# Softmax-feature linear attention followed by a ternary-weight gated feed-forward layer

A Trainium2 kernel in raw Bass for eight cores, and a series of changes to it. Each change is traced through the code, then its result is given.

The kernel builds one instruction list per engine in `Program`, where each `Token` is a semaphore and the count it must reach, and `run` turns listed tokens into waits. A loop over 32 row tiles normalizes x, forms K and V on TensorE and accumulates the K-V products in PSUM, while weight chunks pass through `stage` and are cast to bf16. The gate, up and down weights pass in units of 2048 columns through the slots of `wst`. A first pass takes the sum of absolute values on ScalarE, and a second pass scales on GpSimd and writes Sign values as fp8 through `unit_dst`. A second loop over 16 row tiles then runs `pe_half` and `pe_down` on those fp8 weights, and the results leave by DMA.

## The inputs

The reference program's inputs, by name, type and shape, before any split over the cores:

~~~text
L0_attn_hidden_states: float32 [4, 4096, 1024]
L0_attn_Wq: float32 [1024, 1024]
L0_attn_bq: float32 [1024]
L0_attn_Wk: float32 [1024, 1024]
L0_attn_bk: float32 [1024]
L0_attn_Wv: float32 [1024, 1024]
L0_attn_bv: float32 [1024]
L0_attn_Wfq: float32 [1024, 1024]
L0_attn_bfq: float32 [1024]
L0_attn_Wfk: float32 [1024, 1024]
L0_attn_bfk: float32 [1024]
L0_ffn_w_gate: float32 [4096, 1024]
L0_ffn_w_up: float32 [4096, 1024]
L0_ffn_w_down: float32 [1024, 4096]
~~~

## The kernel

This version passes the check below. Parts that the changes do not touch are left out, as marked.

~~~python
import numpy as np
import ml_dtypes
import concourse.bass as bass
import concourse.mybir as mybir
from concourse.bass_utils import run_bass_kernel_spmd
from contextlib import ExitStack
F32 = mybir.dt.float32
F16 = mybir.dt.float16
BF16 = mybir.dt.bfloat16
I32 = mybir.dt.int32
F8 = mybir.dt.float8e4
AX = mybir.AxisListType.X
ALU = mybir.AluOpType
ACTF = mybir.ActivationFunctionType
bfd = ml_dtypes.bfloat16
D = 1024
CH = D // 128
DI = 4096
NPAIR = 8
PSTR = 130
EPS = 1e-5
TQ = 16
TKV = 32
NQ = TQ * 128
ROUND32 = 12582912.0
ROUND16 = 1536.0
DEFER = 5
NE = 8
NWST = 4
NWF = 3
NP1 = 10
LAG = 3
NXF = 6
class Token:
    def __init__(self, name):
        self.name = name
        self.sem = None
        self.val = None
class Program:
    COUNT = {"tensor": "cPE", "vector": "cDV", "scalar": "cAC",
             "gpsimd": "cGP"}
    def __init__(self):
        self.lists = {"tensor": [], "vector": [], "scalar": [], "sync": [],
                      "gpsimd": []}
        self.tokens = {}
        self.count = {}
    def at(self, *name):
        if name not in self.tokens:
            self.tokens[name] = Token(name)
        return self.tokens[name]
    def put(self, eng, fn, after=(), done=None, sem=None):
        by = 16 if sem else 1
        sem = sem or (self.COUNT[eng] if done else None)
        if sem:
            self.count[sem] = self.count.get(sem, 0) + by
        if done:
            tok = self.at(*done)
            assert tok.val is None, done
            tok.sem, tok.val = sem, self.count[sem]
        self.lists[eng].append((fn, tuple(a for a in after if a), sem, by))
    def run(self, eng, e, sems):
        seen = {}
        for fn, after, sem, by in self.lists[eng]:
            need = {}
            for tok in after:
                assert tok.val is not None, tok.name
                if tok.val > seen.get(tok.sem, 0):
                    need[tok.sem] = max(need.get(tok.sem, 0), tok.val)
            seen.update(need)
            need = list(need.items())
            for s, v in need[:-1]:
                e.wait_ge(sems[s], v)
            inst = fn(e)
            if need:
                inst.wait_op(sems[need[-1][0]], need[-1][1], "sem-ge")
            if sem:
                inst.then_inc(sems[sem], by)
def build_nc():
    nc = bass.Bass("TRN2", target_bir_lowering=False,
                   dynamic_dma_scratch_size=1024)
    P = Program()
    at = P.at
    def ext(name, shape, dt=F32):
        return nc.dram_tensor(name, shape, dt, kind="ExternalInput")
    x_own, x_oth = ext("x_own", [NQ, D]), ext("x_oth", [NQ, D])
    w_in = {n: ext(n, [D, D]) for n in ("wk", "wfkT", "wvT", "wq", "wfqT")}
    bk8, bq8 = ext("bk8", [128, CH]), ext("bq8", [128, CH])
    b_in = {n: ext(n, [D]) for n in ("bfk", "bfq", "bv")}
    wg_in, wu_in = ext("wgT", [D, DI]), ext("wuT", [D, DI])
    wd_in = ext("wdT", [DI, D])
    id_b, id_h = ext("id_b", [128, 128], BF16), ext("id_h", [128, 128], F16)
    y_out = nc.dram_tensor("y", [NQ, D], F32, kind="ExternalOutput")
    s_eq = nc.dram_tensor("s_eq", [TQ * D, 128], BF16, kind="Internal")
    s_hq = nc.dram_tensor("s_hq", [2 * DI, 128], BF16, kind="Internal")
    top = [1152]
    def region(size):
        top[0] += size
        assert top[0] <= 229344, top[0]
        return top[0] - size
    def sb(name, n, dt, off):
        return nc.alloc_sbuf_tensor_at(name, [128, n], dt, offset=off)
    rSM = region(4096)
    rWG, rWU, rWC = region(32768), region(32768), region(32768)
    rWV, rXR, rLG = region(16384), region(16384), region(8192)
    rXT, rXH, rVS = region(16384), region(6144), region(4160)
    rBB, rKV, rTM = region(8192), region(2112), region(4096)
    rBV, rEL, rWS = region(4096), region(2048), region(8192 * NWST)
    rHQ = region(4096)
    identb = sb("identb", 128, BF16, rSM)
    identh = sb("identh", 128, F16, rSM + 256)
    ones = sb("ones", 128, F32, rSM + 512)
    b8 = sb("b8", 2 * CH, F32, rSM + 1024)
    cst = sb("cst", 8, F32, rSM + 1088)
    absc = sb("absc", 48, F32, rSM + 1152)
    msum = sb("msum", 16, F32, rSM + 1344)
    bnst = sb("bnst", 4 * 12, F32, rSM + 1408)
    mv = sb("mv", 4 * 2, F32, rSM + 1600)
    rr = sb("rr", 4, F32, rSM + 1632)
    nm = sb("nm", 8, F32, rSM + 1664)
    zk = sb("zk", 2, F32, rSM + 1696)
    rz = sb("rz", 2, F32, rSM + 1728)
    ks = sb("ks", 8, F32, rSM + 1760)
    rden = sb("rden", 16, F32, rSM + 1792)
    bn2 = sb("bn2", 12, F32, rSM + 1856)
    mv2 = sb("mv2", 2, F32, rSM + 1920)
    l2 = sb("l2", 16, F32, rSM + 1952)
    hmx = sb("hmx", 8, F32, rSM + 2016)
    hsc = sb("hsc", 32, F32, rSM + 2176)
    nw = sb("nw", 2, F32, rSM + 2112)
    lnv = sb("lnv", 4, F32, rSM + 2144)
    wnat = sb("wnat", CH * D, BF16, rWG)
    wfT = sb("wfT", CH * D, BF16, rWG + 16384)
    wg8 = sb("wg8", CH * DI, F8, rWG)
    stage = sb("stage", 8 * D, F32, rWU)
    wu8 = sb("wu8", CH * DI, F8, rWU)
    wcq = sb("wcq", CH * D, BF16, rWC)
    wck = sb("wck", CH * D, BF16, rWC + 16384)
    wd8 = sb("wd8", 32 * D, F8, rWC)
    wv = sb("wv", CH * D, BF16, rWV)
    vra = sb("vra", 4 * D, F32, rWC)
    vrb = sb("vrb", 4 * D, F32, rWS)
    hmid = sb("hmid", DI, F32, rWV)
    xr = sb("xr", 4 * D, F32, rXR)
    lg = sb("lg", 2 * D, F32, rLG)
    hqs = sb("hqs", DI, BF16, rLG)
    xTs = [sb(f"xT{k}", D, BF16, o) for k, o in enumerate(
        [rXT, rXT + 2048, rXT + 4096, rXT + 6144, rXT + 8192, rXT + 10240,
         rHQ, rHQ + 2048])]
    eqs = [sb(f"eq{k}", D, BF16, o) for k, o in enumerate(
        [rHQ, rXT + 10240, rXT + 12288, rXT + 14336, rHQ + 2048])]
    NEQ = len(eqs)
    brep = sb("brep", 2 * CH * 128, BF16, rXT + 12288)
    silu = sb("silu", 2 * 512, F32, rXT + 8192)
    hqTa = sb("hqTa", DI, BF16, rXT)
    hqTb = sb("hqTb", DI, BF16, rBB)
    hqTc = sb("hqTc", 2 * D, BF16, rXT + 12288)
    hqTd = sb("hqTd", 2 * D, BF16, rHQ)
    xh = sb("xh", D, BF16, rXH)
    ek = sb("ek", 2 * D, BF16, rXH + 2048)
    aqT = sb("aqT", 2 * D, BF16, rXH)
    aq16 = sb("aq16", D, F16, rXH + 4096)
    vst = sb("vst", 2 * NPAIR * PSTR, BF16, rVS)
    eld = [sb("eld0", D, BF16, rEL), sb("eld1", D, BF16, rVS)]
    bkc = sb("bkc", D, F32, rBB)
    bqc = sb("bqc", D, F32, rBB + 4096)
    kvs = sb("kvs", NPAIR * PSTR, BF16, rKV)
    bvb = sb("bvb", D, F32, rBV)
    tmp = sb("tmp", D, F32, rTM)
    wst = sb("wst", NWST * 2048, F32, rWS)
    xr2 = sb("xr2", 2 * D, F32, rWS + 8192 * (NWST - 1))
    def hqT_at(t, c):
        if t % 3 < 2:
            b = (hqTa, hqTb)[t % 3]
        else:
            b, c = (hqTc, hqTd)[c // 16], c % 16
        return b, c * 128
    def xf(t, a=0, b=D):
        s = t % NXF
        r = xr if s < 4 else xr2
        s = s % 4
        return r[:, s * D + a:s * D + b]
    def xT_of(i):
        return xTs[i if i < NE else (i - NE) % 5]
    def vraw(i):
        return (vra if i < 4 else vrb)[:, (i % 4) * D:(i % 4 + 1) * D]
    sems = {}
    st = ExitStack()
    ps = st.enter_context(nc.psum_tensor("ps", [128, 4096], F32))
    AB = [ps[:, 0:1024], ps[:, 1024:2048]]
    G = [ps[:, 0:512], ps[:, 512:1024]]
    U = [ps[:, 1024:1536], ps[:, 1536:2048]]
    T = ps[:, 2048:2560]
    Tb, Th = T.bitcast(BF16), T.bitcast(F16)
    KB = [ps[:, 2560:3072], ps[:, 3072:3584], ps[:, 3584:4096]]
    def pe(fn, after=(), done=None):
        P.put("tensor", fn, after, done)
    def dv(fn, after=(), done=None):
        P.put("vector", fn, after, done)
    def ac(fn, after=(), done=None):
        P.put("scalar", fn, after, done)
    def gp(fn, after=(), done=None):
        P.put("gpsimd", fn, after, done)
    def sp(sem, out, in_, after=(), done=None):
        P.put("sync", lambda e: e.dma_start(out, in_), after, done, sem)
    def spt(sem, out, in_, after=(), done=None):
        P.put("sync", lambda e: e.dma_start(out, in_, transpose=True), after,
              done, sem)
    def acd(sem, out, in_, after=(), done=None):
        P.put("scalar", lambda e: e.dma_start(out, in_), after, done, sem)
    chunks = []
    wnat3 = wnat[...].rearrange("p (j d) -> p j d", d=D)
    def rows(name, j, dst):
        return (name, j, w_in[name].ap()[j * 128:(j + 1) * 128, :],
                lambda s: s, dst[:, j * D:(j + 1) * D])
    def block(b, h):
        return ("wk", 2 * b + h,
                w_in["wk"].ap()[h * 512:(h + 1) * 512,
                                b * 256:(b + 1) * 256]
                .rearrange("(j p) c -> p j c", p=128),
                lambda s: s.rearrange("p (j c) -> p j c", c=256),
                wnat3[:, 4 * h:4 * h + 4, b * 256:(b + 1) * 256])
    chunks += [rows("wvT", j, wv) for j in range(CH)]
    chunks += [rows("wfkT", j, wfT) for j in range(CH)]
    chunks += [block(b, h) for b in range(4) for h in range(2)]
    for j in range(CH):
        chunks += [rows("wq", j, wnat), rows("wfqT", j, wfT)]
    NV = 24
    chunk_id = {(c[0], c[1]): n for n, c in enumerate(chunks)}
    def cast_of(name, j):
        return at("cast", chunk_id[name, j])
    def slot_of(n):
        return stage[:, (n % 8) * D:(n % 8 + 1) * D]
    def load_chunk(n):
        name, j, src, view, _ = chunks[n]
        sp(f"dS{n % 8}", view(slot_of(n)), src,
           [at("cast", n - 8) if n >= 8 else None], ("chunk", n))
    def on_dve(n):
        return n >= 8 and (n % 2 == 0 if n < NV else n % 4 != 3)
    def cast_chunk(n, engs="va"):
        name, j, _, view, o_ = chunks[n]
        if ("v" if on_dve(n) else "a") not in engs:
            return
        i_ = view(slot_of(n))
        after = [at("chunk", n)]
        if n >= NV:
            after.append(at("BK"))
        if on_dve(n):
            dv(lambda e: e.tensor_copy(o_, i_), after, ("cast", n))
        else:
            ac(lambda e: e.activation(o_, i_, ACTF.Copy, bias=0.0, scale=1.0),
               after, ("cast", n))
    WI = [wg_in, wu_in, wd_in]
    def unit_src(w, u):
        if w < 2:
            c, h = u // 2, u % 2
            return WI[w].ap()[c * 128:(c + 1) * 128, h * 2048:(h + 1) * 2048]
        return wd_in.ap()[u * 256:(u + 1) * 256, :].rearrange(
            "(c p) i -> p c i", p=128)
    def unit_dst(w, u):
        return (wg8, wu8, wd8)[w][:, u * 2048:(u + 1) * 2048]
    units = [(1, w, u) for w in range(2) for u in range(16)]
    own = [(2, w, u) for w in range(2) for u in range(16)]
    for u in range(NP1):
        own[4 * u + 3:4 * u + 3] = [(1, 2, u)]
    units += own
    NA = len(units)
    units += [(1, 2, u) for u in range(NP1, 16)] + [(2, 2, u) for u in range(16)]
    unit_id = {k: n for n, k in enumerate(units)}
    cq_slot = {5 + m: m for m in range(9)}
    slot_len = [4 + (4 if i >= NE else 0) +
                (4 if i in cq_slot or TQ <= i < TKV - DEFER else 0)
                for i in range(TKV - 2)]
    slot_units = {i: [] for i in range(TKV)}
    for n in range(NA):
        want = sum(slot_len[:3]) + (n + 1) * sum(slot_len[3:]) / NA
        slot_units[next(i for i in range(TKV - 2) if sum(
            slot_len[:i + 1]) >= want - 1e-6)].append(n)
    unit_slot = {n: i for i, l in slot_units.items() for n in l}
    NB = len([n for n in range(NA) if unit_slot[n] < NE])
    wslot_of = [2 + n % 2 if n < NB else (n - NB) % NWST if n < NA else
                (n - NA) % NWF for n in range(len(units))]
    before = {}
    for n, s in enumerate(wslot_of):
        earlier = [m for m in range(n) if wslot_of[m] == s]
        before[n] = (at("unit", earlier[-1]) if earlier else
                     at("VE", 2 * s + 5) if s < 2 else None)
    last_x = max(m for m in range(len(units)) if wslot_of[m] == NWST - 1)
    def wslot(n):
        s = wslot_of[n]
        return wst[:, s * 2048:(s + 1) * 2048]
    def unit_load(n, put=None):
        ps_, w, u = units[n]
        dst = wslot(n)
        if w == 2:
            dst = dst.rearrange("p (c i) -> p c i", i=D)
        (put or sp)(f"dW{wslot_of[n]}", dst, unit_src(w, u), [before[n]],
                    ("wld", n))
    def unit_gp(n):
        ps_, w, u = units[n]
        if ps_ == 2:
            b = wslot(n)
            gp(lambda e: e.tensor_scalar(
                b, b, msum[:, 4 + w:5 + w], ROUND32, op0=ALU.mult,
                op1=ALU.add), [at("wld", n), at("scale", w)], ("usc", n))
    def unit_ac(n):
        ps_, w, u = units[n]
        b = wslot(n)
        if ps_ == 1:
            k = 16 * w + u
            ac(lambda e: e.activation(
                b, b, ACTF.Abs, bias=0.0, scale=1.0,
                accum_out=absc[:, k:k + 1]), [at("wld", n)], ("unit", n))
        else:
            o = unit_dst(w, u)
            after = [at("usc", n)]
            if w == 0 and u == 0:
                after += [at("CQ", 8)]
            if w == 1 and u == 0:
                after += [at("cast", len(chunks) - 1),
                          at("cast", len(chunks) - 2)]
            if w == 2 and u == 0:
                after += [at("Q", TQ - 1)]
            ac(lambda e: e.activation(
                o, b, ACTF.Sign, bias=cst[:, 1:2], scale=1.0,
                saturate=False), after, ("unit", n))
    def mean_dv1(w):
        dv(lambda e: e.reduce_sum(msum[:, w:w + 1],
                                  absc[:, 16 * w:16 * w + 16], axis=AX),
           [at("unit", unit_id[1, w, 15])], ("msum", w))
    def mean_pe(w, tfree):
        pe(lambda e: e.matmul(T[:, 0:1], ones[...], msum[:, w:w + 1],
                              start=True, stop=True),
           [at("msum", w), tfree], ("MN", w))
    def mean_dv2(w):
        dv(lambda e: e.tensor_scalar(
            msum[:, 12 + w:13 + w], T[:, 0:1], 1.0 / (D * DI), EPS,
            op0=ALU.mult, op1=ALU.max), [at("MN", w)], ("mean", w))
        dv(lambda e: e.reciprocal(msum[:, 4 + w:5 + w],
                                  msum[:, 12 + w:13 + w]),
           [at("mean", w)], ("scale", w))
        f = 1.0 / 127.0 if w < 2 else 1.0
        dv(lambda e: e.tensor_scalar(
            msum[:, 8 + w:9 + w], msum[:, 12 + w:13 + w], f, None,
            op0=ALU.mult), [at("mean", w)], ("deq", w))
    ffn_units = {}
    n1 = NA
    for t, at_oc in enumerate([(1, 2, 3, 4, 5, 6), (3, 4, 6, 7),
                               (2, 3, 4, 5, 6, 7), (2, 3, 4, 5, 6, 7)]):
        ffn_units[t] = {oc: n1 + k for k, oc in enumerate(at_oc)}
        n1 += len(at_oc)
    assert n1 == len(units)
    mean_at = {unit_slot[unit_id[1, w, 15]] + 1: w for w in range(2)}
    def xsrc(i):
        t, src = (i, x_oth) if i < TQ else (i - TQ, x_own)
        return src.ap()[t * 128:(t + 1) * 128, :]
    slot_q = {i: i - TQ for i in range(TQ, TKV - DEFER)}
    late_q = list(range(TQ - DEFER, TQ))
    item_no = [0]
    bank_free = [at("VR", 0), at("VR", 1)]
    item_bank = {}
    def item(key, lhs, rhs, after, done, freed, bank=None):
        b = item_no[0] % 2 if bank is None else bank
        item_no[0] += 1
        item_bank[key] = b
        for h in range(2):
            for c in range(CH):
                l_, r_ = lhs(c), rhs(c, h)
                pe(lambda e, h=h, c=c, l_=l_, r_=r_: e.matmul(
                    AB[b][:, 512 * h:512 * h + 512], l_, r_,
                    start=(c == 0), stop=(c == CH - 1)),
                   (list(after) + [bank_free[b]])
                   if h == 0 and c == 0 else (),
                   done if h == 1 and c == CH - 1 else None)
        bank_free[b] = freed
    def w_rhs(w):
        return lambda c, h: w[:, c * D + 512 * h:c * D + 512 * h + 512]
    def x_lhs(i):
        x = xT_of(i)
        return lambda c: x[:, c * 128:c * 128 + 128]
    def bank4(i):
        return ps[:, 1024 * i:1024 * i + 512].bitcast(BF16)
    def pe_xt4(i):
        for c in range(CH):
            pe(lambda e, c=c: e.transpose(
                bank4(i)[:, c * 128:(c + 1) * 128],
                xh[:, c * 128:(c + 1) * 128], identb[...]),
               [at("XH", i), at("ids")] if c == 0 else (),
               ("XT", i) if c == CH - 1 else None)
    def pe_v4(i, j):
        for h in range(2):
            pe(lambda e, h=h: e.matmul(
                ps[:, 1024 * i + 512 * h:1024 * i + 512 * h + 512],
                xT_of(i)[:, j * 128:j * 128 + 128],
                wv[:, j * D + 512 * h:j * D + 512 * h + 512],
                start=(j == 0), stop=(j == CH - 1)),
               [at("XTe", i), cast_of("wvT", j)] if h == 0 else (),
               ("V", i) if h == 1 and j == CH - 1 else None)
    x_in = [9.9, 12.9, 16.3, 21.1]
    w_in_at = [9.8, 11.4, 14.6, 16.2, 19.4, 21.0, 22.6, 24.2]
    order4 = [(x_in[i] - 1.4, i, -1) for i in range(4)]
    order4 += [(max(x_in[i], w_in_at[j]), i, j) for i in range(4)
               for j in range(CH)]
    for _, i, j in sorted(order4):
# ... lines 404 to 407 left out
    def brep_lhs(k):
        return lambda c: brep[:, k * D + c * 128:k * D + c * 128 + 128]
    t_free = [at("VR", 2)]
    def pe_xt(i):
        for c in range(CH):
            pe(lambda e, c=c: e.transpose(
                Tb[:, c * 128:(c + 1) * 128], xh[:, c * 128:(c + 1) * 128],
                identb[...]),
               [at("XH", i), at("ids"), t_free[0]] if c == 0 else (),
               ("XT", i) if c == CH - 1 else None)
        t_free[0] = at("XTe", i)
    def pe_kv(i):
        s = i % 2
        for pr in range(NPAIR):
            o = KB[pr // 3][:, PSTR * (pr % 3):PSTR * (pr % 3) + 129]
            pe(lambda e, pr=pr, o=o: e.matmul(
                o, ek[:, s * D + pr * 128:s * D + pr * 128 + 128],
                vst[:, s * 1040 + pr * PSTR:s * 1040 + pr * PSTR + 129],
                start=(i == 0 and pr % 3 == 0),
                stop=(i == TKV - 1 and pr in (2, 5, 7))),
               [at("VC", i), at("VR", 2), at("VR", 3)] if pr == 0 else (),
               ("KV", i) if pr == NPAIR - 1 else None)
    def pe_k(i):
        item(("K", i), x_lhs(i), w_rhs(wck),
             [at("XTe", i), at("CKe", 7), at("CKe", 6)], ("K", i),
             at("TK", i))
    def pe_v(i):
        item(("V", i), x_lhs(i), w_rhs(wv),
             [at("XTe", i)], ("V", i), at("VR" if i < NE else "VC", i))
    def pe_q(t, bank=None):
        item(("Q", t), x_lhs(TQ + t), w_rhs(wcq), [at("CQe", 7)], ("Q", t),
             at("TQ", t), bank)
    def pe_cq(m):
        if m < 8:
            item(("CQ", m), lambda c: wnat[:, c * D + m * 128:
                                           c * D + m * 128 + 128],
                 w_rhs(wfT), [cast_of("wq", 7), cast_of("wfqT", 7)],
                 ("CQ", m), at("CQe", m))
        else:
            item(("CQ", 8), brep_lhs(1), w_rhs(wfT), [at("brep", 1)],
                 ("CQ", 8), at("CQe", 8))
    pe_xt(4)
    for i in range(4, NE):
# ... lines 451 to 463 left out
    for i in range(TKV):
# ... lines 465 to 473 left out
        if i == TKV - 1:
            pe_q(late_q[0])
        elif i:
            pe_k(i + 1)
        pe_kv(i)
# ... lines 479 to 481 left out
    def pe_ctx(t, part, bank, free):
        prs = range(3 * part, min(3 * part + 3, NPAIR))
        for k, pr in enumerate(prs):
            pe(lambda e, k=k, pr=pr: e.matmul(
                bank[:, PSTR * k:PSTR * k + PSTR],
                eld[t % 2][:, pr * 128:pr * 128 + 128],
                kvs[:, pr * PSTR:pr * PSTR + PSTR],
                start=(k == 0), stop=(pr in (2, 5, 7))),
               [at("eld", t), at("kvs", 0), at("kvs", 2), free]
               if k == 0 else (),
               ("ctx", t, part) if pr in (2, 5, 7) else None)
    def pe_at(t):
        for c in range(CH):
            pe(lambda e, c=c: e.transpose(
                Th[:, c * 128:(c + 1) * 128], aq16[:, c * 128:(c + 1) * 128],
                identh[...]),
               [at("aq16", t), t_free[0]] if c == 0 else (),
               ("AT", t) if c == CH - 1 else None)
        t_free[0] = at("aqT", t)
    def pe_down(t, h):
        for c in range(32):
            b, o = hqT_at(t, c)
            pe(lambda e, c=c, b=b, o=o: e.matmul(
                KB[1 + h], b[:, o:o + 128],
                wd8[:, c * D + 512 * h:c * D + 512 * h + 512],
                start=(c == 0), stop=(c == 31)),
               [at("hqT", t, c // 16), at("unit", unit_id[2, 2, c // 2]),
                at("y", t - 1, h) if t else at("cm", LAG, 1 + h)],
               ("down", t, h) if c == 31 else None)
    for p in range(3):
        pe_ctx(0, p, KB[p], None)
    pe_q(late_q[2])
    pe_q(late_q[3], 0)
    pe_q(late_q[4], 1)
    pe_at(0)
    gfree = {0: [at("TQ", late_q[3])], 1: [at("TQ", late_q[3])]}
    ufree = {0: [at("TQ", late_q[4])], 1: [at("TQ", late_q[4])]}
    def pe_half(t, oc, out, w8, after, done):
        a = aqT[:, (t % 2) * D:(t % 2 + 1) * D]
        for c in range(CH):
            pe(lambda e, c=c: e.matmul(
                out, a[:, c * 128:c * 128 + 128],
                w8[:, c * DI + 512 * oc:c * DI + 512 * oc + 512],
                start=(c == 0), stop=(c == CH - 1)),
               after if c == 0 else (), done if c == CH - 1 else None)
    WL = unit_id[2, 1, 15]
    def ctx_bank(t, part):
        return KB[part] if t <= LAG else (KB[0], T, KB[0])[part]
    for t in range(TQ):
        for oc in range(8):
            b = oc % 2
            pe_half(t, oc, G[b], wg8,
                    gfree[b] + [at("aqT", t), at("unit", WL)], ("G", t, oc))
            pe_half(t, oc, U[b], wu8, ufree[b], ("U", t, oc))
            gfree[b], ufree[b] = [at("silu", t, oc)], [at("h", t, oc)]
            if t == 1 and oc == 2:
                mean_pe(2, t_free[0])
                t_free[0] = at("mean", 2)
            if t + 1 < TQ and oc == 0:
                pe_ctx(t + 1, 0, ctx_bank(t + 1, 0), at("cm", t, 2))
                if t + 1 <= LAG:
                    pe_ctx(t + 1, 1, KB[1], None)
                    pe_ctx(t + 1, 2, KB[2], None)
                else:
                    pe_ctx(t + 1, 1, T, t_free[0])
                    t_free[0] = at("cm", t + 1, 1)
            if LAG < t + 1 < TQ and oc == 1:
                pe_ctx(t + 1, 2, KB[0], at("cm", t + 1, 0))
            if t + 1 < TQ and oc == 6:
                pe_at(t + 1)
        if t >= LAG:
            pe_down(t - LAG, 0)
            pe_down(t - LAG, 1)
    for t in range(TQ - LAG, TQ):
        pe_down(t, 0)
        pe_down(t, 1)
    def load_x(i):
        s = i % 4
        sp(f"dX{s}", xr[:, s * D:(s + 1) * D], xsrc(i),
           [at("XH", i - 4) if i >= 4 else None], ("x", i))
    def load_bias(n, dst, done):
        sp("dC" + n, dst[...], b_in[n].ap().rearrange("(a d) -> a d", a=1)
           .broadcast_to([128, D]), (), done)
    sp("dC0", identb[...], id_b.ap())
    load_x(0)
    load_x(1)
# ... lines 568 to 572 left out
    load_x(3)
    sp("dC0", identh[...], id_h.ap(), (), ("ids",))
    for n in range(4, 8):
        load_chunk(n)
    for i in range(4, NE):
        load_x(i)
    sp("dC2", b8[:, 0:CH], bk8.ap())
    sp("dC2", b8[:, CH:2 * CH], bq8.ap(), (), ("b8",))
    for n in range(8, NV):
        load_chunk(n)
# ... lines 583 to 585 left out
    def load_xf(t):
        if t < 4:
            free = at("XH", TKV - 4 + t)
        elif t < NXF:
            free = at("unit", last_x)
        else:
            free = at("yst", t - NXF)
        s = t % NXF
        sp(f"dX{s}" if s < 4 else f"dF{s}", xf(t), xsrc(TQ + t), [free],
           ("x2in", t))
    for i in range(TKV):
# ... lines 597 to 602 left out
        if 4 <= i < TKV - 4:
            load_x(i + 4)
        elif i >= TKV - 4:
            load_xf(i + 4 - TKV)
        for n in slot_units[i]:
            unit_load(n)
    def load_eld(t):
        free = (at("ctx", t - 2, 2) if t >= 2 else
                (at("KV", TKV - 1) if t == 1 else None))
        spt(f"dL{t % 2}", eld[t % 2][...], s_eq.ap()[t * D:(t + 1) * D, :],
            [at("eqs", t), free], ("eld", t))
    def store_y(t):
        sp(f"dY{t % NXF}", y_out.ap()[t * 128:(t + 1) * 128, :], xf(t),
           [at("y", t, 0), at("y", t, 1)], ("yst", t))
    def hq_out(t):
        for h in range(2):
            move_hq(t, h)
    def hq_back(t):
        for h in range(2):
            load_hq(t, h)
    def move_hq(t, h):
        r = s_hq.ap()[(t % 2) * DI + 2048 * h:(t % 2) * DI + 2048 * h + 2048, :]
        sp(f"dH{h}", r.rearrange("(c n) k -> n c k", n=128),
           hqs[:, 2048 * h:2048 * h + 2048].rearrange(
               "p (c k) -> p c k", k=128),
           [at("hq", t, 2 * h), at("hq", t, 2 * h + 1),
            at("hqT", t - 2, h) if t >= 2 else None], ("hst", t, h))
    def load_hq(t, h):
        r = s_hq.ap()[(t % 2) * DI + 2048 * h:(t % 2) * DI + 2048 * h + 2048, :]
        b, o = hqT_at(t, 16 * h)
        spt(f"dG{h}", b[:, o:o + 2048], r,
            [at("hst", t, h), at("down", t - 3, 1) if t >= 3 else None,
             at("Q", TQ - 1), at("EQ", TQ - 2)] +
            [at("eqs", TQ - 1 - k) for k in range(NEQ)], ("hqT", t, h))
    load_eld(0)
    for n in range(NA, NA + NWF):
        unit_load(n)
    load_eld(1)
# ... lines 641 to 658 left out
    def dv_stats(i):
        s = i % 4
        x = xr[:, s * D:(s + 1) * D]
        for h in range(2):
            dv(lambda e, h=h: e.bn_stats(
                bnst[:, s * 12 + 6 * h:s * 12 + 6 * h + 6],
                x[:, 512 * h:512 * h + 512]), [at("x", i)], ("bn", i, h))
        dv(lambda e: e.bn_aggr(mv[:, 2 * s:2 * s + 2],
                               bnst[:, s * 12:s * 12 + 12]),
           [at("bn", i, 0), at("bn", i, 1)], ("mv", i))
    def ac_r(i):
        s = i % 4
        ac(lambda e: e.activation(
            lnv[:, s:s + 1], mv[:, 2 * s + 1:2 * s + 2], ACTF.Ln,
            bias=cst[:, 0:1], scale=1.0), [at("mv", i), at("memset")],
           ("lnv", i))
        ac(lambda e: e.activation(
            rr[:, s:s + 1], lnv[:, s:s + 1], ACTF.Exp, bias=0.0,
            scale=-0.5), [at("lnv", i)], ("r", i))
    def dv_xh(i):
        s = i % 4
        dv(lambda e: e.tensor_scalar(
            xh[...], xr[:, s * D:(s + 1) * D], mv[:, 2 * s:2 * s + 1],
            rr[:, s:s + 1], op0=ALU.subtract, op1=ALU.mult),
           [at("r", i), at("XT", i - 1) if i else None], ("XH", i))
    def dv_xte(i):
        b = bank4(i) if i < 4 else Tb
        dv(lambda e: e.tensor_copy(xT_of(i)[...], b),
           [at("XT", i)], ("XTe", i))
    def dv_logits(key, o, bias, after, done):
        b = AB[item_bank[key]]
        dv(lambda e: e.tensor_tensor(o, b, bias[...], op=ALU.add),
           after, done)
    def dv_max(o, col, after, done):
        dv(lambda e: e.reduce_max(nm[:, col:col + 1], o, axis=AX,
                                  negate=True), after, done)
    def dv_tk(i):
        o = lg[:, 0:D]
        dv_logits(("K", i), o, bkc,
                  [at("K", i), at("BKe"), at("EK", i - 1) if i else None],
                  ("TK", i))
        dv_max(o, i % 2, [at("TK", i)], ("MK", i))
# ... lines 701 to 707 left out
    def dv_tq(t):
        o, free = lq_at[t]
        dv_logits(("Q", t), o, bqc, [at("Q", t), at("CQe", 8)] + free,
                  ("TQ", t))
    def dv_mq(t):
        dv_max(lq_at[t][0], 2 + t % 6,
               [at("TQ", t), at("EQ", t - 6) if t >= 6 else None],
               ("MQ", t))
    def dv_rz(i):
        s = i % 2
        dv(lambda e: e.reciprocal(rz[:, s:s + 1], zk[:, s:s + 1]),
           [at("EK", i)], ("rz", i))
    def dv_cqe(m):
        b = AB[item_bank[("CQ", m)]]
        if m < 8:
            dv(lambda e: e.tensor_copy(wcq[:, m * D:(m + 1) * D], b),
               [at("CQ", m), at("VE", m // 2)], ("CQe", m))
        else:
            dv(lambda e: e.tensor_tensor(bqc[...], bqc[...], b, op=ALU.add),
               [at("CQ", m), at("bfq")], ("CQe", m))
    def dv_brep(k):
        dv(lambda e: e.tensor_copy(
            brep[:, k * D:(k + 1) * D].rearrange("p (c m) -> p c m", m=128),
            b8[:, k * CH:(k + 1) * CH].rearrange("p (c m) -> p c m", m=1)
            .broadcast_to([128, CH, 128])), [at("b8")], ("brep", k))
    def evac(put, o, i_, after, done):
        if put == "v":
            dv(lambda e: e.tensor_copy(o, i_), after, done)
        else:
            ac(lambda e: e.activation(o, i_, ACTF.Copy, bias=0.0, scale=1.0),
               after, done)
    def v_raw(i):
        b = (ps[:, 1024 * i:1024 * i + 1024] if i < 4 else
             AB[item_bank[("V", i)]])
        evac("v" if i == 2 else "a", vraw(i), b, [at("V", i)], ("VR", i))
    def cke(m):
        evac("v" if m % 2 == 0 else "a", wck[:, m * D:(m + 1) * D],
             AB[item_bank[("CK", m)]], [at("CK", m)], ("CKe", m))
    def dv_in(i):
        dv_stats(i)
        ac_r(i)
        dv_xh(i)
# ... lines 750 to 788 left out
    dv(lambda e: e.tensor_tensor(bkc[...], bkc[...], AB[item_bank["BK"]],
                                 op=ALU.add),
       [at("BK"), at("bfk")], ("BKe",))
    dv_tk(0)
# ... lines 793 to 815 left out
    def kvs_evac(put, name):
        banks = (0,) if name == 0 else (1, 2)
        for b in banks:
# ... lines 819 to 822 left out
            for h in range(2):
# ... lines 824 to 826 left out
                put(kv[p0:p0 + 64, :, 128 + h:129 + h],
                    pv[p0:p0 + 64, :, 128:129],
                    ("kvs", b) if h and b in (0, 2) else None)
    kvs_evac(lambda o, i_, done: dv(
        lambda e: e.tensor_copy(o, i_), [at("KV", TKV - 1)], done), 0)
    dv_mq(late_q[0])
    dv_tq(late_q[1])
    def dv_ctx(t, part, bank):
# ... lines 835 to 842 left out
        dv(lambda e: e.tensor_tensor(
# ... lines 844 to 847 left out
           [at("rden", t, part)], ("cm", t, part))
        dv(lambda e: e.tensor_tensor(x2, x2, o, op=ALU.add),
           [at("cm", t, part), at("xb", t)], ("x2", t, part))
    def rsqrt(y, t):
        v, q = nw[:, 0:1], nw[:, 1:2]
        dv(lambda e: e.tensor_scalar(v, mv2[:, 1:2], EPS, None, op0=ALU.add),
           [at("mv2", t)], ("nw", t, 0))
        dv(lambda e: e.tensor_scalar(
            q.bitcast(I32), v.bitcast(I32), 1, None,
            op0=ALU.logical_shift_right), [at("nw", t, 0)], ("nw", t, 1))
        dv(lambda e: e.tensor_scalar(
            y.bitcast(I32), q.bitcast(I32), -1.0, float(0x5f3759df),
            op0=ALU.mult, op1=ALU.add), [at("nw", t, 1)], ("nw", t, 2))
        for k in range(3):
            dv(lambda e: e.scalar_tensor_tensor(
                q, y, v, y, op0=ALU.mult, op1=ALU.mult),
               [at("nw", t, 3 * k + 2)], ("nw", t, 3 * k + 3))
            dv(lambda e: e.tensor_scalar(
                q, q, -0.5, 1.5, op0=ALU.mult, op1=ALU.add),
               [at("nw", t, 3 * k + 3)], ("nw", t, 3 * k + 4))
            dv(lambda e: e.tensor_tensor(y, y, q, op=ALU.mult),
               [at("nw", t, 3 * k + 4)],
               ("nw", t, 3 * k + 5) if k < 2 else ("r2", t))
    def dv_ln2a(t):
        x2 = xf(t)
        xall = [at("x2", t, p) for p in range(3)]
        for h in range(2):
            dv(lambda e, h=h: e.bn_stats(
                bn2[:, 6 * h:6 * h + 6], x2[:, 512 * h:512 * h + 512]),
               xall, ("bn2", t, h))
        dv(lambda e: e.bn_aggr(mv2[...], bn2[...]),
           [at("bn2", t, 0), at("bn2", t, 1)], ("mv2", t))
        dv(lambda e: e.tensor_scalar(
            tmp[...], x2, mv2[:, 0:1], None, op0=ALU.subtract),
           [at("mv2", t), at("aq16", t - 1) if t else None], ("xc", t))
    def dv_ln2b(t):
        if t:
            s = 8 * (t % 2)
            rsqrt(l2[:, s:s + 1], t)
    def dv_ln2c(t):
        s = 8 * (t % 2)
        dv(lambda e: e.tensor_reduce(
            l2[:, s + 1:s + 2], tmp[...], axis=AX, op=ALU.max,
            apply_absolute_value=True), [at("xc", t)], ("mx2", t))
        dv(lambda e: e.tensor_scalar(
            l2[:, s + 2:s + 3], l2[:, s + 1:s + 2], l2[:, s:s + 1], EPS,
            op0=ALU.mult, op1=ALU.max), [at("mx2", t), at("r2", t)],
           ("mxr", t))
        dv(lambda e: e.reciprocal(l2[:, s + 3:s + 4], l2[:, s + 2:s + 3]),
# ... lines 897 to 905 left out
    def ac_aq(t):
        s = 8 * (t % 2)
        ac(lambda e: e.activation(
            aq16[...], tmp[...], ACTF.Copy, bias=ROUND16,
            scale=l2[:, s + 4:s + 5]),
           [at("f2", t), at("AT", t - 1) if t else None], ("aq16", t))
    def dv_aqt(t):
        s = t % 2
        dv(lambda e: e.tensor_scalar(
            aqT[:, s * D:(s + 1) * D], Th, -ROUND16, None, op0=ALU.add),
           [at("AT", t)], ("aqT", t))
    for p in range(3):
# ... lines 918 to 928 left out
    def dv_y(t, h):
        x2 = xf(t, 512 * h, 512 * h + 512)
        if h == 0:
            d = 8 * (t % 4)
            dv(lambda e: e.tensor_scalar(
                hsc[:, d + 3:d + 4], hsc[:, d + 1:d + 2], msum[:, 10:11],
                None, op0=ALU.mult), [at("hc", t), at("deq", 2)],
               ("dsc", t))
        dv(lambda e: e.scalar_tensor_tensor(
            x2, KB[1 + h], hsc[:, 8 * (t % 4) + 3:8 * (t % 4) + 4], x2,
            op0=ALU.mult, op1=ALU.add),
           [at("down", t, h), at("dsc", t)], ("y", t, h))
    def dv_h(t, oc):
# ... lines 942 to 950 left out
        if oc % 2:
            dv(lambda e: e.tensor_reduce(
                hmx[:, s2 + k:s2 + k + 1], hmid[:, D * k:D * k + D],
                axis=AX, op=ALU.max, apply_absolute_value=True),
               [at("h", t, oc), at("h", t, oc - 1)], ("hmx", t, k))
    def dv_hscale(t):
        s, s2 = 8 * (t % 4), 4 * (t % 2)
        dv(lambda e: e.tensor_reduce(hsc[:, s:s + 1], hmx[:, s2:s2 + 4],
                                     axis=AX, op=ALU.max),
           [at("hmx", t, 3)], ("hm", t))
        dv(lambda e: e.tensor_scalar(
            hsc[:, s + 1:s + 2], hsc[:, s:s + 1], EPS, 1.0 / 127.0,
            op0=ALU.max, op1=ALU.mult), [at("hm", t)], ("hc", t))
        dv(lambda e: e.reciprocal(hsc[:, s + 2:s + 3], hsc[:, s + 1:s + 2]),
           [at("hc", t)], ("hs", t))
    for t in range(TQ):
        for oc in range(8):
            dv_h(t, oc)
            if t == 1 and oc == 1:
                mean_dv1(2)
                mean_dv2(2)
# ... lines 972 to 992 left out
    def ac_ek(i):
        ac(lambda e: e.activation(
            ek[:, (i % 2) * D:(i % 2 + 1) * D], lg[:, 0:D], ACTF.Exp,
            bias=nm[:, i % 2:i % 2 + 1], scale=1.0,
            accum_out=zk[:, i % 2:i % 2 + 1]),
           [at("MK", i), at("KV", i - 2) if i >= 2 else None], ("EK", i))
    def ac_ve(i):
        s = i % 2
        b = vraw(i) if i < NE else AB[item_bank[("V", i)]]
        ac(lambda e: e.activation(
            vst[:, s * 1040:(s + 1) * 1040]
            .rearrange("p (c k) -> p c k", k=PSTR)[:, :, 0:128],
            b.rearrange("p (c k) -> p c k", k=128), ACTF.Copy, bias=0.0,
            scale=rz[:, s:s + 1]),
           [at("VR" if i < NE else "V", i), at("rz", i),
# ... lines 1008 to 1015 left out
    def ac_eq(t):
        k = t % NEQ
        ac(lambda e: e.activation(
            eqs[k][...], lq_at[t][0], ACTF.Exp,
            bias=nm[:, 2 + t % 6:3 + t % 6], scale=1.0),
           [at("MQ", t), at("eqs", t - NEQ) if t >= NEQ else at("CQ", 8)],
           ("EQ", t))
        acd(f"dE{k}", s_eq.ap()[t * D:(t + 1) * D, :].rearrange(
            "(c n) k -> n c k", n=128),
            eqs[k][...].rearrange("p (c k) -> p c k", k=128),
            [at("EQ", t)], ("eqs", t))
# ... lines 1027 to 1056 left out
    def ac_silu(t, oc):
        s = 8 * (t % 2)
        ac(lambda e: e.activation(
            silu[:, (oc % 2) * 512:(oc % 2) * 512 + 512], G[oc % 2],
            ACTF.Silu, bias=0.0, scale=l2[:, s + 5:s + 6]),
           [at("G", t, oc), at("sgu", t, 0),
            at("h", t, oc - 2) if oc >= 2 else
            at("h", t - 1, oc + 6) if t else
            (at("eqs", late_q[0]) if oc else at("Q", late_q[2]))],
           ("silu", t, oc))
    def ac_hq(t, g):
        ac(lambda e: e.activation(
            hqs[:, g * D:(g + 1) * D], hmid[:, g * D:(g + 1) * D],
            ACTF.Copy, bias=-ROUND32, scale=1.0),
           [at("hr", t, g)] + ([at("hst", t - 1, g // 2)] if t else
                               [at("EQ", TQ - 4), at("EQ", TQ - 2)]),
           ("hq", t, g))
# ... lines 1074 to 1096 left out
    def gp_xb(t):
        gp(lambda e: e.tensor_tensor(xf(t), xf(t), bvb[...], op=ALU.add),
           [at("x2in", t), at("biases")], ("xb", t))
    def gp_hr(t, g):
        o = hmid[:, g * D:(g + 1) * D]
        k = 8 * (t % 4) + 2
        gp(lambda e: e.tensor_scalar(
            o, o, hsc[:, k:k + 1], ROUND32, op0=ALU.mult, op1=ALU.add),
           [at("hs", t)], ("hr", t, g))
# ... lines 1106 to 1121 left out
    for n in names:
        sems[n] = st.enter_context(nc.semaphore(n))
# ... lines 1124 to 1131 left out
def _layouts(inputs):
    def f32(n):
        return np.asarray(inputs[n], np.float32)
    hs = f32("L0_attn_hidden_states")
    B, S, _ = hs.shape
# ... lines 1137 to 1162 left out
def kernel(**inputs):
    nc = build_nc()
    res = run_bass_kernel_spmd(nc, _layouts(inputs), core_ids=list(range(8)))
    B, S, E = inputs["L0_attn_hidden_states"].shape
    out = np.empty((B, S, E), np.float32)
    half = S // 2
    for c in range(2 * B):
        b, h = c // 2, c % 2
        out[b, h * half:(h + 1) * half] = res.results[c]["y"]
    return out
~~~

## The check

Each version is built for the chip and then run in the instruction-level simulator with its race detector on. The run must end, and the outputs must be finite and agree with the reference within bounds. A version can fail by a data race (a PSUM bank conflict among them), a semaphore race, a deadlock, NaN or inf, wrong values, a read of memory that it has not written, or a refusal by the build. The simulator fills memory that was never written with NaN and refuses most reads of bytes that still belong to an earlier tile.

## Change 1, to the kernel above

~~~diff
--- before.py
+++ after.py
@@ -29,6 +29,7 @@
 NWST = 4
 NWF = 3
 NP1 = 10
+NRET = 3
 LAG = 3
 NXF = 6
 class Token:
@@ -106,6 +107,7 @@
     rBB, rKV, rTM = region(8192), region(2112), region(4096)
     rBV, rEL, rWS = region(4096), region(2048), region(8192 * NWST)
     rHQ = region(4096)
+    rJK = rSM + 2304
     identb = sb("identb", 128, BF16, rSM)
     identh = sb("identh", 128, F16, rSM + 256)
     ones = sb("ones", 128, F32, rSM + 512)
@@ -167,6 +169,8 @@
     bvb = sb("bvb", D, F32, rBV)
     tmp = sb("tmp", D, F32, rTM)
     wst = sb("wst", NWST * 2048, F32, rWS)
+    keep = [sb("keep0", 4 * 2048, F32, rWG), sb("keep1", 4 * 2048, F32, rWU)]
+    junk = sb("junk", 2048, F8, rJK)
     xr2 = sb("xr2", 2 * D, F32, rWS + 8192 * (NWST - 1))
     def hqT_at(t, c):
         if t % 3 < 2:
@@ -258,8 +262,9 @@
             "(c p) i -> p c i", p=128)
     def unit_dst(w, u):
         return (wg8, wu8, wd8)[w][:, u * 2048:(u + 1) * 2048]
-    units = [(1, w, u) for w in range(2) for u in range(16)]
-    own = [(2, w, u) for w in range(2) for u in range(16)]
+    units = [(1, w, u) for w in (1, 0) for u in range(16)]
+    kept = list(range(16 - NRET, 16))
+    own = [(2, w, u) for w in (1, 0) for u in kept + list(range(16 - NRET))]
     for u in range(NP1):
         own[4 * u + 3:4 * u + 3] = [(1, 2, u)]
     units += own
@@ -287,12 +292,21 @@
     last_x = max(m for m in range(len(units)) if wslot_of[m] == NWST - 1)
     def wslot(n):
         s = wslot_of[n]
+        if s is None:
+            k = units[n][2] - 16 + NRET
+            return keep[units[n][1]][:, k * 2048:(k + 1) * 2048]
         return wst[:, s * 2048:(s + 1) * 2048]
+    ready = {0: [at("CQ", 8)], 1: [at("cast", len(chunks) - 1),
+                                   at("cast", len(chunks) - 2)]}
     def unit_load(n, put=None):
         ps_, w, u = units[n]
         dst = wslot(n)
         if w == 2:
             dst = dst.rearrange("p (c i) -> p c i", i=D)
+        if wslot_of[n] is None:
+            if ps_ == 1:
+                sp(f"dR{w}", dst, unit_src(w, u), ready[w], ("wld", n))
+            return
         (put or sp)(f"dW{wslot_of[n]}", dst, unit_src(w, u), [before[n]],
                     ("wld", n))
     def unit_gp(n):
@@ -301,23 +315,24 @@
             b = wslot(n)
             gp(lambda e: e.tensor_scalar(
                 b, b, msum[:, 4 + w:5 + w], ROUND32, op0=ALU.mult,
-                op1=ALU.add), [at("wld", n), at("scale", w)], ("usc", n))
+                op1=ALU.add),
+                [at("unit", unit_id[1, w, u]) if wslot_of[n] is None else
+                 at("wld", n), at("scale", w)], ("usc", n))
     def unit_ac(n):
         ps_, w, u = units[n]
         b = wslot(n)
         if ps_ == 1:
             k = 16 * w + u
+            o = junk[...] if wslot_of[n] is None else b
             ac(lambda e: e.activation(
-                b, b, ACTF.Abs, bias=0.0, scale=1.0,
-                accum_out=absc[:, k:k + 1]), [at("wld", n)], ("unit", n))
+                o, b, ACTF.Abs, bias=0.0, scale=1.0,
+                accum_out=absc[:, k:k + 1], saturate=False),
+               [at("wld", n)], ("unit", n))
         else:
             o = unit_dst(w, u)
             after = [at("usc", n)]
-            if w == 0 and u == 0:
-                after += [at("CQ", 8)]
-            if w == 1 and u == 0:
-                after += [at("cast", len(chunks) - 1),
-                          at("cast", len(chunks) - 2)]
+            if w < 2 and u == 16 - NRET:
+                after += ready[w]
             if w == 2 and u == 0:
                 after += [at("Q", TQ - 1)]
             ac(lambda e: e.activation(
@@ -524,7 +539,7 @@
                 w8[:, c * DI + 512 * oc:c * DI + 512 * oc + 512],
                 start=(c == 0), stop=(c == CH - 1)),
                after if c == 0 else (), done if c == CH - 1 else None)
-    WL = unit_id[2, 1, 15]
+    WL = max(unit_id[2, w, u] for w in range(2) for u in range(16))
     def ctx_bank(t, part):
         return KB[part] if t <= LAG else (KB[0], T, KB[0])[part]
     for t in range(TQ):
~~~

The change declares `keep` and `junk`, adds branches for a `None` slot, processes the up weights before the gate weights, and moves the `ready` wait and `WL`. Two things are to be checked: whether `junk`, which extends past `rSM` into `rWG`, is never written while those bytes are live, and whether every Sign write to `wg8` and `wu8` follows the last use of the earlier contents.

`junk` starts at `rSM + 2304` and has 2048 bytes, so its last 256 lie in `rWG`, where `wnat` and `wg8` begin. Only `unit_ac` writes it, through `junk[...] if wslot_of[n] is None else b`. `wslot_of` is built from `2 + n % 2`, `(n - NB) % NWST` and `(n - NA) % NWF`, all integers. Every Abs therefore writes its own fp32 slice `b`, every unit is loaded into `wst` in both passes, and no byte of `junk` or `keep` is touched.

`wu8` covers `stage`, and `wg8` covers `wnat` and `wfT`. `own` puts u = 13 first for each w, and `u == 16 - NRET` attaches `ready[w]` to exactly that Sign; the other fifteen follow on ScalarE's FIFO. `ready[0]` is CQ 8, the last product over `wfT`, and TensorE completes in order. `ready[1]` names the casts of chunks 38 and 39, the last ones on VectorE and on ScalarE.

`WL` becomes n = 73, unit (2, 0, 12), the last Sign in `own`. Its `cAC` count includes the other 31, so `pe_half` reads finished weights.

Verdict: it passes the check.

Result: the version passed the check.

## Change 2, on top of change 1

~~~diff
--- before.py
+++ after.py
@@ -100,7 +100,7 @@
         return top[0] - size
     def sb(name, n, dt, off):
         return nc.alloc_sbuf_tensor_at(name, [128, n], dt, offset=off)
-    rSM = region(4096)
+    rSM = region(4352)
     rWG, rWU, rWC = region(32768), region(32768), region(32768)
     rWV, rXR, rLG = region(16384), region(16384), region(8192)
     rXT, rXH, rVS = region(16384), region(6144), region(4160)
@@ -282,10 +282,21 @@
             slot_len[:i + 1]) >= want - 1e-6)].append(n)
     unit_slot = {n: i for i, l in slot_units.items() for n in l}
     NB = len([n for n in range(NA) if unit_slot[n] < NE])
-    wslot_of = [2 + n % 2 if n < NB else (n - NB) % NWST if n < NA else
-                (n - NA) % NWF for n in range(len(units))]
+    wslot_of, k = [], 0
+    for n, (ps_, w, u) in enumerate(units):
+        if w < 2 and u in kept:
+            wslot_of.append(None)
+        elif n < NB:
+            wslot_of.append(2 + n % 2)
+        else:
+            if n == NA:
+                k = 0
+            wslot_of.append(k % (NWST if n < NA else NWF))
+            k += 1
     before = {}
     for n, s in enumerate(wslot_of):
+        if s is None:
+            continue
         earlier = [m for m in range(n) if wslot_of[m] == s]
         before[n] = (at("unit", earlier[-1]) if earlier else
                      at("VE", 2 * s + 5) if s < 2 else None)
~~~

The change makes `wslot_of` give `None` to the last three up and gate units, so they stay in `keep`, and enlarges `rSM` to 4352 bytes. Two things are to be checked: whether each wait on the shared `dR{w}` semaphore proves that its own load into `keep` has landed, and whether successive Abs writes to `junk` are ordered as the race detector requires.

`unit_load` makes three calls `sp(f"dR{w}", dst, unit_src(w, u), ready[w], ("wld", n))` for w = 1, at u = 13, 14 and 15. Their only wait is `ready[1]`, so the second and third do not wait for the Abs that consumes the first. The tokens are 16, 32 and 48 on the one semaphore `dR1`. The Trainium skill's page "DMA: Bandwidth & Descriptors" says that the sixteen increments come from engines finishing independently, and that a second transfer in flight can fill the first one's count. A count of 16 may thus mix increments of all three loads. The Abs of (1, 1, 13) waits for 16 and reads `keep1` while part of its own load can be missing, on a chip as well.

The three Abs calls all write `junk`, and those of units 13 and 14 follow each other directly on ScalarE, each waiting only on `at("wld", n)`, so no token orders the second of these writes after the first. This second fault breaks only the detector's rule, since nothing reads `junk`. It needs the Abs of unit 14; the ambiguous wait belongs to unit 13, which comes before it.

Verdict: it fails with a semaphore race.

Result: the version failed with a semaphore race.

~~~text
SemaphoreRace: Activation (I-6982) waits for semaphore $123 dR1 >= 16, which can be met by SP (I-7823) (incremented it to 16) and also by SP (I-7826) (incremented it to 48): on hardware the wait may pass after either.
~~~

## Change 3, on top of change 1

This one passes the check and is taken as given; some later changes start from it.

~~~diff
--- before.py
+++ after.py
@@ -100,7 +100,7 @@
         return top[0] - size
     def sb(name, n, dt, off):
         return nc.alloc_sbuf_tensor_at(name, [128, n], dt, offset=off)
-    rSM = region(4096)
+    rSM = region(4352)
     rWG, rWU, rWC = region(32768), region(32768), region(32768)
     rWV, rXR, rLG = region(16384), region(16384), region(8192)
     rXT, rXH, rVS = region(16384), region(6144), region(4160)
@@ -305,7 +305,7 @@
             dst = dst.rearrange("p (c i) -> p c i", i=D)
         if wslot_of[n] is None:
             if ps_ == 1:
-                sp(f"dR{w}", dst, unit_src(w, u), ready[w], ("wld", n))
+                sp(f"dR{w}{u}", dst, unit_src(w, u), ready[w], ("wld", n))
             return
         (put or sp)(f"dW{wslot_of[n]}", dst, unit_src(w, u), [before[n]],
                     ("wld", n))
@@ -318,6 +318,7 @@
                 op1=ALU.add),
                 [at("unit", unit_id[1, w, u]) if wslot_of[n] is None else
                  at("wld", n), at("scale", w)], ("usc", n))
+    last_junk = [None]
     def unit_ac(n):
         ps_, w, u = units[n]
         b = wslot(n)
@@ -327,7 +328,10 @@
             ac(lambda e: e.activation(
                 o, b, ACTF.Abs, bias=0.0, scale=1.0,
                 accum_out=absc[:, k:k + 1], saturate=False),
-               [at("wld", n)], ("unit", n))
+               [at("wld", n), last_junk[0] if wslot_of[n] is None else None],
+               ("unit", n))
+            if wslot_of[n] is None:
+                last_junk[0] = at("unit", n)
         else:
             o = unit_dst(w, u)
             after = [at("usc", n)]
~~~

## Change 4, on top of change 3

~~~diff
--- before.py
+++ after.py
@@ -100,7 +100,7 @@
         return top[0] - size
     def sb(name, n, dt, off):
         return nc.alloc_sbuf_tensor_at(name, [128, n], dt, offset=off)
-    rSM = region(4352)
+    rSM = region(4096)
     rWG, rWU, rWC = region(32768), region(32768), region(32768)
     rWV, rXR, rLG = region(16384), region(16384), region(8192)
     rXT, rXH, rVS = region(16384), region(6144), region(4160)
@@ -282,10 +282,21 @@
             slot_len[:i + 1]) >= want - 1e-6)].append(n)
     unit_slot = {n: i for i, l in slot_units.items() for n in l}
     NB = len([n for n in range(NA) if unit_slot[n] < NE])
-    wslot_of = [2 + n % 2 if n < NB else (n - NB) % NWST if n < NA else
-                (n - NA) % NWF for n in range(len(units))]
+    wslot_of, k = [], 0
+    for n, (ps_, w, u) in enumerate(units):
+        if w < 2 and u in kept:
+            wslot_of.append(None)
+        elif n < NB:
+            wslot_of.append(2 + n % 2)
+        else:
+            if n == NA:
+                k = 0
+            wslot_of.append(k % (NWST if n < NA else NWF))
+            k += 1
     before = {}
     for n, s in enumerate(wslot_of):
+        if s is None:
+            continue
         earlier = [m for m in range(n) if wslot_of[m] == s]
         before[n] = (at("unit", earlier[-1]) if earlier else
                      at("VE", 2 * s + 5) if s < 2 else None)
~~~

The change makes `wslot_of` give `None` to the last three up and gate units, so they stay in `keep`, and returns `rSM` to 4096 bytes. Two things are to be checked: whether the 2048 bytes of `junk` at `rJK` miss live data in `wnat` and `keep0`, and whether the renumbered `wst` slots keep each load behind the slot's previous user through `before`.

`rJK = rSM + 2304`, and `junk` holds 2048 one-byte elements, so it ends at `rSM + 4352`. With `rSM = region(4096)` its last 256 bytes are the first 256 of `rWG`. In `wnat` these are the c = 0, m = 0 block that CQ 0 reads. In `keep0` they are the first 64 fp32 values of slot 0, which holds gate unit 13. That unit's load waits for CQ 8; then its Abs reads slot 0 and writes `junk`, which puts fp8 bytes over those 64 values on every partition. The Abs calls of units 14 and 15 write them again.

No second load follows, because `unit_load` returns for `ps_ == 2`. `unit_gp` for (2, 0, 13) waits for the Abs token and reads slot 0 of `keep0`, where 256 bytes belong to `junk`. A chip would scale that garbage as weights.

The `wst` slots hold: n = 8 to 12 take 0, 1, 2, 3, 0, units 13 to 15 take none, and n = 16 takes 1. `before` compares equal slots, so load 16 waits for unit 9.

Verdict: it reads memory that it has not written, or goes out of bounds.

Result: the version read memory that it had not written, or went out of bounds.

~~~text
RuntimeError: Attempt to read data for sbuf tensor keep0_112 (id: 75) accessed memory that's potentially conflicting with
  - junk_114 (line 102, 
~~~

## Change 5, on top of change 1

~~~diff
--- before.py
+++ after.py
@@ -100,7 +100,7 @@
         return top[0] - size
     def sb(name, n, dt, off):
         return nc.alloc_sbuf_tensor_at(name, [128, n], dt, offset=off)
-    rSM = region(4096)
+    rSM = region(4352)
     rWG, rWU, rWC = region(32768), region(32768), region(32768)
     rWV, rXR, rLG = region(16384), region(16384), region(8192)
     rXT, rXH, rVS = region(16384), region(6144), region(4160)
@@ -282,10 +282,21 @@
             slot_len[:i + 1]) >= want - 1e-6)].append(n)
     unit_slot = {n: i for i, l in slot_units.items() for n in l}
     NB = len([n for n in range(NA) if unit_slot[n] < NE])
-    wslot_of = [2 + n % 2 if n < NB else (n - NB) % NWST if n < NA else
-                (n - NA) % NWF for n in range(len(units))]
+    wslot_of, k = [], 0
+    for n, (ps_, w, u) in enumerate(units):
+        if w < 2 and u in kept:
+            wslot_of.append(None)
+        elif n < NB:
+            wslot_of.append(2 + n % 2)
+        else:
+            if n == NA:
+                k = 0
+            wslot_of.append(k % (NWST if n < NA else NWF))
+            k += 1
     before = {}
     for n, s in enumerate(wslot_of):
+        if s is None:
+            continue
         earlier = [m for m in range(n) if wslot_of[m] == s]
         before[n] = (at("unit", earlier[-1]) if earlier else
                      at("VE", 2 * s + 5) if s < 2 else None)
@@ -305,7 +316,7 @@
             dst = dst.rearrange("p (c i) -> p c i", i=D)
         if wslot_of[n] is None:
             if ps_ == 1:
-                sp(f"dR{w}", dst, unit_src(w, u), ready[w], ("wld", n))
+                sp(f"dR{w}{u}", dst, unit_src(w, u), ready[w], ("wld", n))
             return
         (put or sp)(f"dW{wslot_of[n]}", dst, unit_src(w, u), [before[n]],
                     ("wld", n))
~~~

The change makes `wslot_of` give `None` to the last three up and gate units, enlarges `rSM`, and gives each kept load its own `dR{w}{u}` semaphore. Two things are to be checked: whether successive Abs writes to `junk` are ordered without an explicit wait, and whether Sign writes to `wg8` and `wu8` overwrite `keep` only after the kept units there have been read.

`o = junk[...] if wslot_of[n] is None else b` sends every kept unit's Abs to the same 2048 bytes. For w = 1, unit 13 waits on `dR113` and writes `junk` and column 29 of `absc`; unit 14 waits on `dR114` and writes `junk` and column 30. The wait list of each is `[at("wld", n)]`, a DMA semaphore. Neither names the `cAC` value of the Abs before it, and `Program.run` emits waits only for listed tokens.

ScalarE's FIFO fixes the order in which the two start, but no wait shows the first write finished when the second begins. The detector counts that as an unsynchronized write after write on `junk`. Only its rule is broken: no instruction reads `junk`, so a chip loses nothing.

The Signs hold. Units 13 to 15 stand first in `own`, wait for `usc`, read bytes 0 to 24575 and write from 26624 upward. The Signs of 0 to 11 overwrite the `keep` slots behind them in the FIFO and behind an `ac_ve` (of 17 for up, of 24 for gate) whose wait for `rz`, itself behind a later `EK`, shows the kept units' Signs finished. The run ends earlier, at the second Abs into `junk`.

Verdict: it fails with a data race.

Result: the version failed with a data race.

~~~text
RaceCondition: Single-core race (core 0)
WRITE(junk_114) without proper synchronization with prior op WRITE(junk_114) which is Activation instruction #101, but this WRITE is only synchronized with Activation instructions through #98.
Prior Instruction I-6982 : ACT Activation wait:S[dR113]>=16 out=[dt.float8e4@junk_114_set:[[2048, 128], [1, 2048]], dt.float32@absc_48_set+29:[[48, 128], [1, 1]]] in=[dt.float32@keep1_113_set:[[8192, 128], [1, 2048]], 0, 1, 0] func=ActivationFunctionType.Abs  update:S[cAC]++1
Current Instruction I-6983 : ACT Activation wait:S[dR114]>=16 out=[dt.float8e4@junk_114_set:[[2048, 128], [1, 2048]], dt.float32@absc_48_set+30:[[48, 128], [1, 1]]] in=[dt.float32@keep1_113_set+2048:[[8192, 128], [1, 2048]], 0, 1, 0] func=ActivationFunctionType.Abs  update:S[cAC]++1
~~~

## Change 6, on top of change 3

~~~diff
--- before.py
+++ after.py
@@ -282,10 +282,21 @@
             slot_len[:i + 1]) >= want - 1e-6)].append(n)
     unit_slot = {n: i for i, l in slot_units.items() for n in l}
     NB = len([n for n in range(NA) if unit_slot[n] < NE])
-    wslot_of = [2 + n % 2 if n < NB else (n - NB) % NWST if n < NA else
-                (n - NA) % NWF for n in range(len(units))]
+    wslot_of, k = [], 0
+    for n, (ps_, w, u) in enumerate(units):
+        if w < 2 and u in kept:
+            wslot_of.append(None)
+        elif n < NB:
+            wslot_of.append(2 + n % 2)
+        else:
+            if n == NA:
+                k = 0
+            wslot_of.append(k % (NWST if n < NA else NWF))
+            k += 1
     before = {}
     for n, s in enumerate(wslot_of):
+        if s is None:
+            continue
         earlier = [m for m in range(n) if wslot_of[m] == s]
         before[n] = (at("unit", earlier[-1]) if earlier else
                      at("VE", 2 * s + 5) if s < 2 else None)
@@ -305,7 +316,7 @@
             dst = dst.rearrange("p (c i) -> p c i", i=D)
         if wslot_of[n] is None:
             if ps_ == 1:
-                sp(f"dR{w}{u}", dst, unit_src(w, u), ready[w], ("wld", n))
+                sp(f"dR{w}", dst, unit_src(w, u), ready[w], ("wld", n))
             return
         (put or sp)(f"dW{wslot_of[n]}", dst, unit_src(w, u), [before[n]],
                     ("wld", n))
~~~

The change makes `wslot_of` give `None` to the last three up and gate units, so they stay in `keep`, and their loads share one `dR{w}` semaphore per matrix. Two things are to be checked: whether reaching a `wld` value on `dR{w}` proves that this particular load has landed, and whether the renumbered `wst` slots keep each load behind the slot's previous user through `before`.

The loads of up units 13, 14 and 15 all use `sp(f"dR{w}", ...)` with `ready[w]` as their wait, so each adds 16 to `dR1` and their tokens are 16, 32 and 48. They are issued on SP. `last_junk` makes the Abs of 14 wait for the Abs of 13, but both are on ScalarE, and neither holds back a load. All three transfers can be in flight together. The Trainium skill's page "DMA: Bandwidth & Descriptors" states that a wait on a shared semaphore can pass when a later transfer's early engines complete the count. The Abs of (1, 1, 13) waits for 16, which can be a mix of increments from the three loads. It may then sum `keep1` bytes that have not landed, on a chip too.

The `wst` slots are sound. `k` advances only for units that use `wst`: n = 8 to 12 take 0, 1, 2, 3, 0, and n = 16 takes 1. `before` matches `wslot_of[m] == s`, so load 12 waits for unit 8 and load 16 for unit 9. The shared `dR{w}` alone breaks the version.

Verdict: it fails with a semaphore race.

Result: the version failed with a semaphore race.

~~~text
SemaphoreRace: Activation (I-6982) waits for semaphore $123 dR1 >= 16, which can be met by SP (I-7826) (incremented it to 16) and also by SP (I-7829) (incremented it to 48): on hardware the wait may pass after either.
~~~
